# GRU over a sequence followed by a top-2 mixture-of-experts feed-forward block

A Trainium2 kernel in Tile, and a series of changes to it. Each change is traced through the code, then its result is given.

The kernel runs 256 GRU steps for eight sequences, in 16 blocks of 16 steps, with gate seeds copied into PSUM banks and the recurrent matmuls accumulated on top. Between steps it fits in the routing of the previous block, at set steps, and a paced queue of pieces: input projections for later blocks and the shared expert, which has four chunks of 256 here (`NSH` is 4, so `NSH * NF` is eight units). VectorE work for those pieces is deferred in `afterwards` and issued when a step has room for it, or earlier when `bank_of` or a consumer forces it. A tail finishes the last shared units and the routing, then gathers rows per expert tile and scatter-adds the weighted results into `out`. Engines follow the order written under `tc.manual_schedule()`, and semaphores and pool slots come from the tracked reads and writes.

## The kernel

This version passes the check below.

~~~python
from collections import deque
from contextlib import ExitStack
import concourse.bass as bass
import concourse.tile as tile
from concourse import mybir
from concourse.masks import make_identity, make_upper_triangular
from concourse._compat import with_exitstack
F32 = mybir.dt.float32
BF16 = mybir.dt.bfloat16
I32 = mybir.dt.int32
AF = mybir.ActivationFunctionType
ALU = mybir.AluOpType
AX = mybir.AxisListType
PSUM = bass.MemoryType.PSUM
P = 128
TS = 16
SC = 4
NS = 2
NH = 4
@with_exitstack
def kernel_body(
    ctx: ExitStack,
    tc: tile.TileContext,
    x: bass.AP,
    h0: bass.AP,
    w_ih: bass.AP,
    w_hh: bass.AP,
    b_ih: bass.AP,
    b_hh: bass.AP,
    w_gate: bass.AP,
    w_gate_up: bass.AP,
    w_down: bass.AP,
    w_sh_gate_up: bass.AP,
    w_sh_down: bass.AP,
    out: bass.AP,
):
    nc = tc.nc
    B, T, D = x.shape
    G3 = w_ih.shape[1]
    E = w_gate.shape[1]
    IM = w_down.shape[1]
    ISH = w_sh_down.shape[0]
    NQ = D // P
    NB = T // TS
    NSH = ISH // IM
    NF = IM // P
    assert B * TS == P and D == 512 and G3 == 3 * D and IM == 256 and ISH % IM == 0
    NTOK = B * T
    NT = (2 * NTOK - E) // P + E
    NM = NTOK // P
    NW = NQ + NF
    assert NT <= P and E * NW == 2 * 2 * 3 * NQ
    const = ctx.enter_context(tc.tile_pool(name="const", bufs=1))
    wts = ctx.enter_context(tc.tile_pool(name="wts", bufs=1))
    xpool = ctx.enter_context(tc.tile_pool(name="xpool", bufs=3))
    state = ctx.enter_context(tc.tile_pool(name="state", bufs=1))
    two = ctx.enter_context(tc.tile_pool(name="two", bufs=2))
    three = ctx.enter_context(tc.tile_pool(name="three", bufs=3))
    dram = ctx.enter_context(tc.tile_pool(name="dram", bufs=1, space=bass.MemoryType.DRAM))
    ps_gru = ctx.enter_context(tc.tile_pool(name="ps_gru", bufs=1, space=PSUM))
    ps_mm = ctx.enter_context(tc.tile_pool(name="ps_mm", bufs=3, space=PSUM))
    ps_o = ctx.enter_context(tc.tile_pool(name="ps_o", bufs=2, space=PSUM))
    ctx.enter_context(tc.manual_schedule())
    x_tiles = {}
    NG = 4
    turns = [(j, c, slice(32 * j + TS * c, 32 * j + TS * (c + 1))) for j in range(4) for c in range(2)]
    def load_x(k):
        xt = xpool.tile([P, NG, P], F32, tag="x", name=f"x_{k}")
        v = x.rearrange("(g c) t (j m) -> j c t g m", c=2, j=4)
        for j, c, ps in turns:
            nc.sync.dma_start(xt[ps], v[j, c, k * TS : (k + 1) * TS])
        x_tiles[k] = xt
    def load_x_plain(k):
        xt = xpool.tile([P, D], F32, tag="x", name=f"x_{k}")
        nc.sync.dma_start(xt, x[:, k * TS : (k + 1) * TS, :])
        x_tiles[k] = xt
    def by_state(w):
        v = w.rearrange("(j q i) n -> j i q n", j=4, i=32)
        return [(slice(32 * j, 32 * j + 32), v[j]) for j in range(4)]
    we = wts.tile([P, E, NW, D], F32, name="we")
    wih = we[:, E - 2 : E].rearrange("p e w n -> p (e w n)").rearrange("p (q n) -> p q n", q=NQ)
    whh = we[:, E - 4 : E - 2].rearrange("p e w n -> p (e w n)").rearrange("p (q n) -> p q n", q=NQ)
    bias = const.tile([P, G3], F32, name="bias")
    bias_h = we[:, 0, 0:2].rearrange("p w n -> p (w n)")
    load_x_plain(0)
    for q in range(NQ):
        if q == NQ - 1:
            nc.sync.dma_start(bias, b_ih.partition_broadcast(P))
            nc.sync.dma_start(bias_h, b_hh[0 : 2 * D].partition_broadcast(P))
        nc.sync.dma_start(wih[:, q], w_ih.rearrange("(p q) n -> q p n", q=NQ)[q])
    load_x_plain(1)
    w_hh_v = w_hh.rearrange("(q p) n -> p q n", p=P)
    for g in (0, 2, 1):
        cols = slice(g * D, (g + 1) * D)
        nc.sync.dma_start(whh[:, :, cols], w_hh_v[:, :, cols])
    load_x(2)
    h = state.tile([P, NQ, 32], F32, name="h")
    nc.vector.memset(h, 0.0)
    h0v = h0.rearrange("b (q j i) -> b j q i", q=NQ, j=4)
    for j in range(4):
        nc.scalar.dma_start(h[32 * j : 32 * j + B], h0v[:, j])
    nc.scalar.activation(const.tile([P, 1], F32, name="warm"), h[:, 0, B : B + 1], AF.Sigmoid)
    wg = wts.tile([P, NQ, 32], F32, name="wg")
    nc.vector.memset(wg, 0.0)
    wsu = [wts.tile([P, NQ, 2, IM], F32, name=f"wsu_{c}") for c in range(NSH)]
    wsd = [wts.tile([P, NF, D], F32, name=f"wsd_{c}") for c in range(NSH)]
    loads = deque()
    def load(*parts):
        def issue():
            for tile_, src in parts:
                nc.gpsimd.dma_start(tile_, src)
        loads.append(issue)
    def load_shared():
        load((wg[:, :, 0:E], w_gate.rearrange("(q p) e -> p q e", p=P)))
        up = w_sh_gate_up.rearrange("d (two c f) -> two c d f", two=2, f=IM)
        down = w_sh_down.rearrange("(c f p) n -> c p f n", p=P, f=NF)
        for c in range(NSH):
            for two_i in range(2):
                src = up[two_i, c].rearrange("(q p) f -> p q f", p=P)
                for qs in (slice(0, NQ // 2), slice(NQ // 2, NQ)):
                    load((wsu[c][:, qs, two_i, :], src[:, qs]))
            for f in range(NF):
                load((wsd[c][:, f, :], down[c][:, f, :]))
    def load_expert(e):
        for ps, src in by_state(w_gate_up[e]):
            load((we[ps, e, 0:NQ, :], src))
        for f in range(NF):
            load((we[:, e, NQ + f, :], w_down[e, f * P : (f + 1) * P, :]))
    seeds = [const.tile([P, SC, 2 * P], F32, name=f"seeds_{i}") for i in range(NS)]
    seeds_n = [const.tile([P, SC, P], F32, name=f"seeds_n_{i}") for i in range(NS)]
    seed_hn = we[:, 0, 2, 0:P]
    states = [const.tile([P, NQ, 32], F32, name=f"hT_{i}") for i in range(NH)]
    nc.vector.memset(seeds[0], 0.0)
    ident = const.tile([P, P], F32, name="ident")
    make_identity(nc, ident)
    banks = {g: ps_gru.tile([P, D], F32, name=f"ps_{g}") for g in "rnz"}
    for bank in banks.values():
        nc.tensor.matmul(
            bank[:, 0:P], seeds[0][:, 0, 0:P], seeds[0][:, 0, 0:P], start=True, stop=True
        )
    xT_of = {}
    def turn_x_plain(k):
        ps = ps_o.tile([P, NQ, P], F32, tag="po", name=f"xTp_{k}")
        xt = x_tiles.pop(k)
        for q in range(NQ):
            nc.tensor.transpose(ps[:, q, :], xt.rearrange("p (m q) -> p q m", q=NQ)[:, q], ident)
        xT_of[k] = two.tile([P, NG, NQ, 32], F32, tag="xrT", name=f"xT_{k}")
        nc.vector.tensor_copy(
            xT_of[k].rearrange("p g q s -> p q g s"), ps.rearrange("p q (g s) -> p q g s", g=NG)
        )
    turn_x_plain(0)
    for st in [seed_hn, *seeds[1:], *states]:
        nc.vector.memset(st, 0.0)
    tri = const.tile([P, P], BF16, name="tri")
    make_upper_triangular(nc, tri, val=1.0, diag=False)
    ones = const.tile([P, P], BF16, name="ones")
    nc.gpsimd.memset(ones, 1.0)
    before = const.tile([P, E, E], F32, name="before")
    upto = const.tile([P, E, E], F32, name="upto")
    nc.gpsimd.memset(before, 0.0)
    nc.gpsimd.memset(upto, 0.0)
    for e in range(E):
        if e:
            nc.gpsimd.memset(before[:, e, 0:e], 1.0)
        nc.gpsimd.memset(upto[:, e, 0 : e + 1], 1.0)
    def counting(name, n, base, step, channel):
        i = const.tile([P, n], I32, name=f"{name}_i")
        nc.gpsimd.iota(i, [[step, n]], base=base, channel_multiplier=channel)
        f = const.tile([P, n], F32, name=name)
        nc.vector.tensor_copy(f, i)
        return f
    part = counting("part", 1, 0, 0, 1)
    first_place = counting("first_place", E, 0, NTOK, 0)
    full = counting("full", NM, 0, P, 0)
    behind = counting("behind", 1, P - 1, 0, -1)
    ahead = counting("ahead", 1, 1 - P, 0, 1)
    row_of = counting("row_of", 1, 0, 0, 1)
    seq_i = const.tile([P, 1], I32, name="seq_i")
    nc.gpsimd.iota(seq_i, [[0, 1]], base=0, channel_multiplier=1)
    nc.vector.tensor_scalar(seq_i, seq_i, TS.bit_length() - 1, None, ALU.arith_shift_right)
    nc.vector.tensor_scalar(seq_i, seq_i, T - TS, None, ALU.mult)
    nc.vector.tensor_tensor(row_of, row_of, seq_i, ALU.add)
    said_0 = const.tile([P, E, 2], F32, name="said_0")
    said = [const.tile([P, 2, 2], F32, name=f"said_{i}") for i in range(1, 3)]
    sel = const.tile([P, E], F32, name="sel")
    nc.vector.tensor_reduce(
        sel, ident.rearrange("p (q x) -> p x q", q=4)[:, 0:E, :], AX.X, ALU.add
    )
    gi = const.tile([P, 4, 3, P], F32, name="gi")
    gi_dram = [
        [
            dram.tile([4, B, TS, P], F32, name=f"gid_n_{i}"),
            dram.tile([4, B, TS, 2 * P], F32, name=f"gid_rz_{i}"),
        ]
        for i in range(NB)
    ]
    b_hn = b_hh[2 * D : G3].rearrange("(q j i) -> j q i", q=NQ, j=4)
    for j in range(4):
        nc.gpsimd.dma_start(
            seed_hn[32 * j : 32 * j + B].rearrange("b (q i) -> b q i", q=NQ),
            b_hn[j].partition_broadcast(B),
        )
    for tile_ in seeds_n:
        nc.gpsimd.tensor_copy(tile_, seed_hn.unsqueeze(1).broadcast_to([P, SC, P]))
    rows = dram.tile([B, T, D], F32, name="rows")
    listed = dram.tile([E * NM + 1, P, 2], F32, name="listed")
    vacant = we[:, 1, 0].rearrange("p (l v) -> p l v", v=2)[:, 0:P]
    lanes = we[:, 1, 1, 0:P].bitcast(I32)
    nc.gpsimd.iota(lanes, [[T, B], [1, TS]], base=0, channel_multiplier=0)
    nc.vector.memset(vacant[:, :, 1], 0.0)
    nc.vector.tensor_copy(vacant[:, :, 0], lanes)
    load((listed[0 : E * NM], vacant), (listed[E * NM : E * NM + 1], vacant[0:1]))
    spare = deque()
    def for_transposes(shape, name):
        spare.rotate(-1)
        n = shape[0] * (shape[1] if len(shape) > 1 else 1)
        bank = spare[0][:, 0:n]
        return bank if len(shape) == 1 else bank.rearrange("p (a b) -> p a b", b=shape[1])
    turned_x = {}
    def transpose_x(k):
        xT = two.tile([P, NG, NQ, 32], F32, tag="xrT", name=f"xT_{k}")
        nc.vector.transpose(
            xT.rearrange("p g q s -> p (g q s)"), x_tiles.pop(k).rearrange("p g (i q) -> p g q i", q=NQ)
        )
        xT_of[k] = xT
        if k + 1 < NB:
            load_x(k + 1)
    def multiply(ps, lhs, rhs, start, stop):
        for c in range(4):
            nc.tensor.matmul(
                ps[32 * c : 32 * c + 32],
                lhs(c),
                rhs,
                start=start,
                stop=stop,
                skip_group_check=True,
            )
    def columns(t_):
        return lambda c: t_[:, 32 * c : 32 * c + 32]
    WINDOW = 1.1
    afterwards = deque()
    class Piece:
        def __init__(self, issue, end=None, parts=NQ, cost=1, size=P):
            self.issue, self.end, self.parts, self.cost, self.size = issue, end, parts, cost, size
            self.done = 0
        def left(self):
            return (self.parts - self.done) * self.cost
        def run(self, room):
            a, b = self.done, self.parts
            if room is not None:
                b = min(b, a + int(room / self.cost + 0.5))
            if b > a or self.parts == 0:
                self.issue(slice(a * self.size, b * self.size))
            self.done = b
            if b == self.parts and self.end is not None:
                self.end()
            return (b - a) * self.cost
    def matmul_piece(issue, end=None):
        return Piece(issue, end)
    def afterward(cost, work):
        item = [cost, work]
        afterwards.append(item)
        def needed():
            while item in afterwards:
                afterwards.popleft()[1]()
        return needed
    held = deque(maxlen=3)
    def bank_of(shape, name):
        if len(held) == 3:
            for needed in held[0]:
                needed()
        readers = []
        held.append(readers)
        return ps_mm.tile(shape, F32, tag="mm", name=name), readers
    def catch_up(room):
        while afterwards and (room is None or afterwards[0][0] <= room):
            cost, work = afterwards.popleft()
            work()
            if room is not None:
                room -= cost
    def project(k, g):
        box = {}
        def issue(q, cols):
            if q == 0 and cols.start == 0:
                if k in turned_x:
                    turned_x.pop(k)()
                box["ps"], box["readers"] = bank_of([P, D], f"gip_{k}_{g}")
            multiply(
                box["ps"][:, cols],
                lambda c: xT_of[k][:, c, q, :],
                wih[:, q, g * D + cols.start : g * D + cols.stop],
                start=(q == 0 and cols.start == 0),
                stop=(q == NQ - 1 and cols.stop == D),
            )
        def by_group(t_):
            return t_.rearrange("p (q j i) -> p j q i", q=NQ, j=4)
        def end():
            box["readers"].append(afterward(0.66, add_bias))
        def add_bias():
            nc.vector.tensor_tensor(
                gi[:, :, g, :].rearrange("p j (q i) -> p j q i", q=NQ),
                by_group(box["ps"]),
                by_group(bias[:, g * D : (g + 1) * D]),
                ALU.add,
            )
            if g > 0:
                to = gi_dram[k][g % 2].rearrange("j b t n -> (b t) j n")
                projected.add((k, "rzn"[g]))
                by = nc.sync if k else nc.scalar
                if g == 1:
                    by.dma_start(to.rearrange("p j (a n) -> p j a n", a=2), gi[:, :, 0:2, :])
                else:
                    by.dma_start(to, gi[:, :, 2, :])
        return [
            matmul_piece(lambda cols, q=q: issue(q, cols), end if q == NQ - 1 else None)
            for q in range(NQ)
        ]
    projected = set()
    def load_seeds(c, of="nz"):
        k, o = divmod(c * SC, TS)
        steps = slice(o, o + SC)
        for g in of:
            assert (k, g) in projected
            tile_, at_row, src = (
                (seeds_n[c % NS], B, gi_dram[k][0]) if g == "n" else (seeds[c % NS], 0, gi_dram[k][1])
            )
            for j in range(4):
                by = nc.sync if c else nc.scalar
                row = 32 * j + at_row
                by.dma_start(tile_[row : row + B], src[j, :, steps, :])
    def open_gate(n, g):
        if n >= T:
            return
        c, t = divmod(n, SC)
        if g == "n":
            src = seeds_n[c % NS][:, t]
        else:
            src = seeds[c % NS][:, t].rearrange("p (a n) -> p a n", a=2)[:, "rz".index(g)]
        nc.scalar.copy(banks[g][:, 0:P], src)
    whh_v = whh.rearrange("p q (a k j i) -> p q a j k i", a=3, k=NQ, j=4)
    hc_of = {}
    def hc_of_block(k):
        return hc_of[k // 2][:, NG * (k % 2) : NG * (k % 2) + NG]
    turned_gates = {g: state.tile([P, NQ, 32], F32, name=f"{g}T") for g in "rnz"}
    hn = state.tile([P, NQ, B], F32, name="hn")
    def step(n):
        k, t = divmod(n, TS)
        c, ts = divmod(n, SC)
        hT, new = states[n % NH], states[(n + 1) % NH][:, :, 0:B]
        for g, bank in banks.items():
            a = "rzn".index(g)
            for q in range(NQ):
                for j in range(4):
                    nc.tensor.matmul(
                        bank[32 * j : 32 * j + B, 0:P].rearrange("b (k i) -> b k i", k=NQ),
                        hT[:, q, 0:B],
                        whh_v[:, q, a, j, :],
                        start=False,
                        stop=(q == NQ - 1),
                        skip_group_check=True,
                    )
        def turned(g):
            gT = turned_gates[g]
            nc.vector.transpose(gT.rearrange("p a b -> p (a b)"), banks[g][:, 0:P])
            return gT
        r = turned("r")[:, :, 0:B]
        nc.scalar.activation(r, r, AF.Sigmoid)
        open_gate(n + 1, "r")
        nT = turned("n")
        nc.vector.tensor_tensor(r, nT[:, :, 0:B], r, ALU.mult)
        open_gate(n + 1, "n")
        nc.vector.tensor_tensor(r, nT[:, :, B : 2 * B], r, ALU.add)
        nn = r
        nc.scalar.activation(nn, nn, AF.Tanh)
        z = turned("z")[:, :, 0:B]
        nc.scalar.activation(z, z, AF.Sigmoid)
        open_gate(n + 1, "z")
        nc.vector.tensor_tensor(hn, hT[:, :, 0:B], nn, ALU.subtract)
        nc.vector.tensor_tensor(z, z, hn, ALU.mult)
        nc.vector.tensor_tensor(new, nn, z, ALU.add)
        if t == 0 and k % 2 == 0:
            hc_of[k // 2] = two.tile([P, 2 * NG, NQ, 32], F32, tag="hc", name=f"hc_{k // 2}")
        nc.scalar.copy(
            hc_of_block(k).rearrange("p g q (c t) -> p q g c t", t=TS)[:, :, :, :, t],
            new.rearrange("p q (g c) -> p q g c", c=2),
        )
    lg_of, rank_of, any_of, places_of, chosen, weight_of = {}, {}, {}, {}, {}, {}
    count = const.tile([P, E], BF16, name="count")
    def choose(k):
        hc = hc_of_block(k)
        ps = bank_of([P, P + E], f"lgp_{k}")[0]
        for q in range(NQ):
            nc.tensor.matmul(
                ps[32 * q : 32 * q + 32, 0:P], wg[:, q, :], hc[:, :, q, :], start=True, stop=True
            )
        parts = two.tile([P, P], F32, tag="parts", name=f"parts_{k}", bufs=1)
        nc.scalar.copy(parts, ps[:, 0:P])
        lg_of[k] = ps, parts
    def sum_logits(k):
        ps, parts = lg_of[k]
        multiply(ps[:, P : P + E], columns(parts), sel, start=True, stop=True)
        lg = two.tile([P, E], F32, tag="lg", name=f"lg_{k}")
        nc.scalar.copy(lg, ps[:, P : P + E])
        lg_of[k] = lg
    def order_experts(k):
        lg = lg_of[k]
        of_j = lg.unsqueeze(1).broadcast_to([P, E, E])
        of_e = lg.unsqueeze(2).broadcast_to([P, E, E])
        gt = two.tile([P, E, E], F32, tag="gt", name=f"gt_{k}", bufs=1)
        eq = two.tile([P, E, E], F32, tag="eq", name=f"eq_{k}", bufs=1)
        nc.vector.tensor_tensor(gt, of_j, of_e, ALU.is_gt)
        nc.vector.tensor_tensor(eq, of_j, of_e, ALU.is_equal)
        nc.vector.tensor_tensor(eq, eq, before, ALU.mult)
        nc.vector.tensor_tensor(gt, gt, eq, ALU.add)
        rank = two.tile([P, E], F32, tag="rank", name=f"rank_{k}")
        nc.vector.tensor_reduce(rank, gt, AX.X, ALU.add)
        rank_of[k] = rank
    def weigh(k):
        lg, rank = lg_of.pop(k), rank_of.pop(k)
        ch = two.tile([P, 2, E], F32, tag="ch", name=f"ch_{k}")
        for i in range(2):
            nc.vector.tensor_scalar(ch[:, i, :], rank, float(i), None, ALU.is_equal)
        any_ = two.tile([P, E], BF16, tag="any", name=f"any_{k}")
        nc.vector.tensor_tensor(any_, ch[:, 0, :], ch[:, 1, :], ALU.add)
        any_of[k] = any_
        gap8 = two.tile([P, E], F32, tag="gap8", name=f"gap8_{k}")
        nc.vector.tensor_tensor(gap8, ch[:, 0, :], ch[:, 1, :], ALU.subtract)
        nc.vector.tensor_tensor(gap8, gap8, lg, ALU.mult)
        gap = two.tile([P, 1], F32, tag="gap", name=f"gap_{k}")
        nc.vector.tensor_reduce(gap, gap8, AX.X, ALU.add)
        w2 = two.tile([P, 2], F32, tag="w2", name=f"w2_{k}")
        nc.scalar.activation(w2[:, 0:1], gap, AF.Sigmoid)
        nc.scalar.activation(w2[:, 1:2], gap, AF.Sigmoid, scale=-1.0)
        chosen[k] = ch
        weight_of[k] = w2
    def weigh_all(k):
        ch, w2 = chosen.pop(k), weight_of.pop(k)
        comb = said_0[:, :, 1]
        nc.vector.tensor_scalar(comb, ch[:, 0, :], w2[:, 0:1], None, ALU.mult)
        nc.vector.scalar_tensor_tensor(comb, ch[:, 1, :], w2[:, 1:2], comb, ALU.mult, ALU.add)
        nc.vector.tensor_scalar(
            said_0[:, :, 0], row_of.broadcast_to([P, E]), 0.0, None, ALU.add
        )
    def count_places(k):
        any_ = any_of[k]
        ps = bank_of([P, E], f"posp_{k}")[0]
        multiply(ps, columns(tri), any_, start=True, stop=(k == 0))
        if k:
            multiply(ps, columns(ones), count, start=False, stop=True)
        places_of[k] = ps
    def give_places(k):
        any_, ps = any_of.pop(k), places_of.pop(k)
        place = two.tile([P, E], F32, tag="place", name=f"place_{k}")
        nc.vector.tensor_tensor(place, ps, first_place, ALU.add)
        if k == 0:
            last = two.tile([P, E], F32, tag="last", name="last", bufs=1)
            nc.vector.tensor_scalar(last, any_, ahead, behind, ALU.mult, ALU.add)
            pl = two.tile([P, E], I32, tag="pl_0", name="pl_0", bufs=1)
            nc.vector.tensor_tensor(pl, place, last, ALU.add)
            nc.vector.tensor_copy(count, any_)
        else:
            ch, w2 = chosen.pop(k), weight_of.pop(k)
            nc.vector.tensor_tensor(ch, ch, place.unsqueeze(1).broadcast_to([P, 2, E]), ALU.mult)
            plf = two.tile([P, 2], F32, tag="plf", name=f"plf_{k}")
            nc.vector.tensor_reduce(plf, ch, AX.X, ALU.add)
            pl = two.tile([P, 2], I32, tag="pl", name=f"pl_{k}")
            nc.vector.tensor_copy(pl, plf)
            nc.vector.tensor_scalar(
                said[k % 2][:, :, 0], row_of.broadcast_to([P, 2]), float(k * TS), None, ALU.add
            )
            nc.vector.tensor_copy(said[k % 2][:, :, 1], w2)
            nc.vector.tensor_tensor(count, count, any_, ALU.add)
        places_of[k] = pl
    def enter(k, i):
        pl = places_of[k]
        nc.gpsimd.indirect_dma_start(
            out=listed.rearrange("r p v -> (r p) v"),
            out_offset=bass.IndirectOffsetOnAxis(ap=pl[:, i : i + 1], axis=0),
            in_=(said[k % 2] if k else said_0)[:, i, :],
            in_offset=None,
        )
    def send_rows(k):
        hr = two.tile([P, NG, P], F32, tag="y", name=f"hr_{k}")
        nc.vector.transpose(
            hr.rearrange("p g m -> p (g m)"), hc_of_block(k).rearrange("p g q s -> p (g q s)")
        )
        v = rows.rearrange("(g c) t (j m) -> j c t g m", c=2, j=4)
        for j, c, ps in turns:
            nc.sync.dma_start(v[j, c, k * TS : (k + 1) * TS], hr[ps])
    laid = {}
    def small(shape, tag, dtype=F32):
        return two.tile([P, *shape], dtype, tag=tag, name=tag, bufs=1)
    def lay_tiles(part_no):
        if part_no == 0:
            ps = bank_of([P, E], "cntp")[0]
            nc.tensor.matmul(ps, ones, count, start=True, stop=True)
            cnt = small([E], "cnt")
            nc.vector.tensor_copy(cnt, ps)
            more = small([E, NM], "parts")
            nc.vector.tensor_tensor(
                more,
                cnt.unsqueeze(2).broadcast_to([P, E, NM]),
                full.unsqueeze(1).broadcast_to([P, E, NM]),
                ALU.is_gt,
            )
            nt = small([E], "nte")
            nc.vector.tensor_reduce(nt, more, AX.X, ALU.add)
            ee = small([E, E], "ee")
            nc.vector.tensor_tensor(ee, upto, nt.unsqueeze(1).broadcast_to([P, E, E]), ALU.mult)
            cum = small([E], "cum")
            nc.vector.tensor_reduce(cum, ee, AX.X, ALU.add)
            past = small([E], "past")
            nc.vector.tensor_scalar(past, cum, part, None, ALU.is_le)
            ex = small([1], "ex")
            nc.vector.tensor_reduce(ex, past, AX.X, ALU.add)
            spread = small([NT + 1], "spread", BF16)
            nc.vector.tensor_scalar(spread[:, 0:NT], ident[:, 0:NT], ex, None, ALU.mult)
            nc.vector.tensor_tensor(spread[:, NT:], ident[:, 0:1], cum[:, E - 1 : E], ALU.mult)
            nc.vector.tensor_tensor(past, past, nt, ALU.mult)
            no = small([1], "no")
            nc.vector.tensor_reduce(no, past, AX.X, ALU.add)
            nc.vector.tensor_tensor(no, part, no, ALU.subtract)
            nc.vector.scalar_tensor_tensor(no, ex, float(NM), no, ALU.mult, ALU.add)
            at = small([1], "at", I32)
            nc.vector.tensor_scalar(at, no, float(E * NM), None, ALU.min)
            got = small([P, 2], "nT")
            nc.gpsimd.indirect_dma_start(
                out=got.rearrange("i p v -> i (p v)"),
                out_offset=None,
                in_=listed.rearrange("r p v -> r (p v)"),
                in_offset=bass.IndirectOffsetOnAxis(ap=at, axis=0),
            )
            laid.update(spread=spread, got=got)
        elif part_no == 1:
            ps = bank_of([P, NT + 1], "exp")[0]
            nc.tensor.matmul(ps, ones, laid["spread"], start=True, stop=True)
            steer = small([NT + 1], "steer", I32)
            nc.vector.tensor_scalar(steer[:, 0:NT], ps[:, 0:NT], float(E - 1), None, ALU.min)
            nc.vector.tensor_copy(steer[:, NT:], ps[:, NT:])
            laid["steer"] = steer
        else:
            ps = for_transposes([2, P], "listp")
            for v in range(2):
                nc.tensor.transpose(ps[:, v, :], laid["got"][:, :, v], ident)
            row = small([NT], "row", I32)
            nc.vector.tensor_copy(row, ps[:, 0, 0:NT])
            share = small([NT], "share")
            nc.vector.tensor_copy(share, ps[:, 1, 0:NT])
            laid.update(row=row, share=share)
    po_of = {}
    def gated(ps, act):
        nc.scalar.activation(act, ps[:, 0:IM], AF.Sigmoid)
        weighted(ps, act)
    def weighted(ps, act):
        nc.vector.tensor_tensor(act, ps[:, 0:IM], act, ALU.mult)
        nc.vector.tensor_tensor(act, ps[:, IM : 2 * IM], act, ALU.mult)
    def unit(name, box, lhs, w_up, w_down_, done, before_):
        def up(q):
            if q == 0:
                box["ps"] = bank_of([P, 2 * IM], f"gu_{name}")[0]
            nc.tensor.matmul(box["ps"], lhs(q), w_up(q), start=(q == 0), stop=(q == NQ - 1))
            if q == NQ - 1:
                up_end()
        def up_end():
            box["act"] = three.tile([P, IM], F32, tag="act", name=f"act_{name}")
            gated(box["ps"], box["act"])
        def turn():
            ps = for_transposes([NF, P], f"actTp_{name}")
            for f in range(NF):
                nc.tensor.transpose(ps[:, f, :], box["act"][:, f * P : (f + 1) * P], ident)
            actT = two.tile([P, NF, P], F32, tag="again", name=f"actT_{name}")
            nc.scalar.copy(actT, ps)
            box["actT"] = actT
        def down(f):
            done(f, box["actT"][:, f, :], w_down_(f))
        return (
            [before_],
            [lambda q=q: up(q) for q in range(NQ)],
            [turn],
            [lambda f=f: down(f) for f in range(NF)],
        )
    again, summed = {}, {}
    def load_again(k):
        again[k] = two.tile([P, D], F32, tag="again", name=f"again_{k}")
        nc.sync.dma_start(again[k], x[:, k * TS : (k + 1) * TS, :])
    def shared_unit(m, u, n):
        c, f = divmod(u, NF)
        box = {}
        def up(two_i, qs):
            if two_i == 0 and qs[0] == 0:
                box["ps"], box["readers"] = bank_of([P, 2, 2 * P], f"gu_s{u}_{m}")
            for q in qs:
                for g in range(4):
                    fs = slice(f * P + 32 * g, f * P + 32 * g + 32)
                    nc.tensor.matmul(
                        box["ps"][32 * g : 32 * g + 32, two_i, :],
                        wsu[c][:, q, two_i, fs],
                        hc_of[m][:, :, q, :],
                        start=(two_i == 0 and q == 0),
                        stop=(q == NQ - 1),
                        skip_group_check=True,
                    )
            if two_i == 1 and qs[-1] == NQ - 1:
                act = three.tile([P, 2 * P], F32, tag="act", name=f"act_s{u}_{m}")
                ps = box["ps"].rearrange("p two t -> p (two t)")
                nc.scalar.activation(act, ps[:, 0:IM], AF.Sigmoid)
                box["act"] = act
                box["gated"] = afterward(0.9, lambda: weighted(ps, act))
                box["readers"].append(box["gated"])
        def up_piece(two_i):
            return Piece(lambda qs: up(two_i, range(qs.start, qs.stop)), cost=2, size=1)
        def down(b, cols):
            k = 2 * m + b
            box["gated"]()
            if u == 0 and cols.start == 0:
                if k - 2 in summed:
                    summed.pop(k - 2)()
                po_of[k] = ps_o.tile([P, D], F32, tag="po", name=f"po_{k}")
            multiply(
                po_of[k][:, cols],
                columns(box["act"][:, b * P : (b + 1) * P]),
                wsd[c][:, f, cols],
                start=(u == 0 and cols.start == 0),
                stop=(u == n - 1 and cols.stop == D),
            )
            if u == n - 1 and cols.stop == D:
                summed[k] = afterward(0.66, lambda: add_up(k))
        def add_up(k):
            xt = again.pop(k)
            nc.vector.tensor_tensor(xt, po_of.pop(k), xt, ALU.add)
            nc.sync.dma_start(out[:, k * TS : (k + 1) * TS, :], xt)
        return (
            [up_piece(two_i) for two_i in range(2)],
            [matmul_piece(lambda cols, b=b: down(b, cols)) for b in range(2)],
        )
    xr_of = {}
    def fetch_rows(i):
        if i < NT:
            xr_of[i] = xpool.tile([P, D], F32, tag="x", name=f"xr_{i}")
            nc.gpsimd.indirect_dma_start(
                out=xr_of[i],
                out_offset=None,
                in_=rows.rearrange("b t d -> (b t) d"),
                in_offset=bass.IndirectOffsetOnAxis(ap=laid["row"][:, i : i + 1], axis=0),
            )
    def tile_unit(i):
        box = {}
        def before_():
            ps = for_transposes([NQ, P], f"xrTp_{i}")
            xr = xr_of.pop(i)
            for q in range(NQ):
                nc.tensor.transpose(ps[:, q, :], xr[:, q * P : (q + 1) * P], ident)
            xrT = two.tile([P, NQ, P], F32, tag="xrT", name=f"xrT_{i}")
            nc.scalar.copy(xrT, ps)
            box["xrT"] = xrT
            if i + 2 not in (always, always + 1):
                fetch_rows(i + 2)
        def weights(w):
            if "e" not in box:
                box["e"] = nc.values_load(
                    laid["steer"][0:1, i : i + 1],
                    engines=(mybir.EngineType.PE,),
                    min_val=0,
                    max_val=E - 1,
                )
            return we[:, bass.ds(box["e"], 1), w, :].rearrange("p o n -> p (o n)")
        def done(f, lhs, rhs):
            if f == 0:
                box["y"] = bank_of([P, D], f"yp_{i}")[0]
            nc.tensor.matmul(box["y"], lhs, rhs, start=(f == 0), stop=(f == NF - 1))
            if f == NF - 1:
                y = two.tile([P, D], F32, tag="y", name=f"y_{i}")
                nc.vector.tensor_scalar(
                    y, box["y"], laid["share"][:, i : i + 1], None, ALU.mult
                )
                nc.gpsimd.indirect_dma_start(
                    out=out.rearrange("b t d -> (b t) d"),
                    out_offset=bass.IndirectOffsetOnAxis(
                        ap=laid["row"][:, i : i + 1], axis=0
                    ),
                    in_=y,
                    in_offset=None,
                    compute_op=ALU.add,
                )
        return unit(
            f"t{i}",
            box,
            lambda q: box["xrT"][:, q, :],
            lambda q: weights(q),
            lambda f: weights(NQ + f),
            done,
            before_,
        )
    queue = deque()
    under_way = {"up": None, "turn": None}
    down_later = deque()
    def feed_shared(m, u):
        up, down = shared_unit(m, u, NSH * NF)
        queue.extend(up)
        down_later.append(down)
        if len(down_later) > 2:
            queue.extend(down_later.popleft())
    def run_tile(stages):
        last, oldest = under_way["up"], under_way["turn"]
        ups = last[1] if last else []
        for work in [
            *(stages[0] if stages else []),
            *ups[: NQ // 2],
            *(oldest[2] if oldest else []),
            *ups[NQ // 2 :],
            *(oldest[3] if oldest else []),
        ]:
            work()
        under_way.update(up=stages, turn=last)
    nc.vector.transpose(states[0].rearrange("p q b -> p (q b)"), h.rearrange("p q i -> p (q i)"))
    nc.vector.tensor_tensor(bias[:, 0 : 2 * D], bias[:, 0 : 2 * D], bias_h, ALU.add)
    first = [project(0, g) for g in range(3)]
    for q in range(NQ):
        for g in range(3):
            first[g][q].run(None)
    catch_up(None)
    load_seeds(0, "z")
    load_seeds(0, "n")
    load_shared()
    projections = deque()
    for k in range(1, NB):
        for g in range(3):
            projections.extend(project(k, g))
            if g == 1 and k + 1 < NB:
                projections.append(
                    Piece(lambda _: None, lambda k=k: turn_x_afterwards(k + 1), parts=0)
                )
    def turn_x_afterwards(k):
        turned_x[k] = afterward(1.1, lambda: transpose_x(k))
    turn_x_plain(1)
    for _ in range(NQ + NQ // 2):
        projections.popleft().run(None)
    catch_up(None)
    load_seeds(1)
    for g in banks:
        open_gate(0, g)
    for k in range(NB):
        at = {}
        def when(t, cost, busy, work):
            at.setdefault(t, []).append((cost, busy, work))
        if k > 0:
            steps_ = (
                (choose, 1, 0), (sum_logits, 0.5, 0), (order_experts, 0, 1.2), (weigh, 0, 1.0),
                (count_places, 0.5, 0), (give_places, 0, 1.2), (send_rows, 0, 0.75),
            )
            for t, (f, cost, busy) in enumerate(steps_):
                when(t, cost, busy, lambda f=f, k=k: f(k - 1))
            if k == 1:
                when(4, 0, 0.7, lambda k=k: weigh_all(k - 1))
            for i in range(2 if k > 1 else E):
                when(6 + i if k > 1 else 5 + 4 * i // 3, 0, 0, lambda k=k, i=i: enter(k - 1, i))
        if k > 1 and k % 2:
            for b in (3, 2):
                when(6, 0, 0, lambda k=k, b=b: load_again(k - b))
        if k == 2:
            for e in range(E - 4):
                load_expert(e)
        if k == NB - 1:
            for e in (E - 2, E - 1):
                load_expert(e)
        quota = 33 * NQ if k < 2 else sum(p.left() for p in projections) / max(1, NB - 1 - k)
        while projections and quota > 0:
            quota -= projections[0].left()
            queue.append(projections.popleft())
        assert k == NB - 1 or len(projections) <= 13 * (NB - 2 - k), "the next block's are made"
        if k > 1:
            half = NSH * NF // 2
            for u in range(half):
                feed_shared(k // 2 - 1, half * (k % 2) + u)
        all_of_it = sum(p.left() for p in queue)
        all_of_it += sum(cost for pieces in at.values() for cost, _, _ in pieces)
        spent = 0.0
        for t in range(TS):
            n = k * TS + t
            step(n)
            if (n + 1) % SC == 0 and n + 1 < T and (n + 1) // SC + NS - 1 < T // SC:
                load_seeds((n + 1) // SC + NS - 1)
            room = WINDOW
            for cost, busy, work in at.get(t, ()):
                work()
                spent += cost
                room -= busy
            catch_up(room)
            if loads and (k < 2 or k == NB - 1 or t % 2):
                loads.popleft()()
            due = all_of_it * (t + 1) / TS
            while queue and (queue[0].left() == 0 or due - spent >= 0.5 * queue[0].cost):
                spent += queue[0].run(due - spent)
                if queue[0].left() == 0:
                    queue.popleft()
        assert not queue
    catch_up(None)
    spare.extend(banks.values())
    k = NB - 1
    assert not loads
    for e in (E - 4, E - 3):
        load_expert(e)
    MM = NQ
    routing = [
        (0, choose), (MM, sum_logits), (2 * MM, order_experts), (2 * MM, weigh),
        (5 * MM, count_places), (5 * MM, give_places), (5 * MM, lambda k: enter(k, 0)), (5 * MM, lambda k: enter(k, 1)), (6 * MM, send_rows),
        (7 * MM, lambda k: lay_tiles(0)), (8 * MM, lambda k: load_again(k - 1)),
        (8 * MM, load_again), (14 * MM, lambda k: lay_tiles(1)),
        (22 * MM, lambda k: lay_tiles(2)),
        (22 * MM, lambda k: fetch_rows(0)), (22 * MM, lambda k: fetch_rows(1)),
    ]
    for u in range(NSH * NF):
        feed_shared(k // 2, u)
    while down_later:
        queue.extend(down_later.popleft())
    spent = 0.0
    while queue or routing:
        while routing and (spent >= routing[0][0] or not queue):
            routing.pop(0)[1](k)
        if queue:
            queue.popleft().run(None)
            spent += MM
            catch_up(None)
        if loads:
            loads.popleft()()
    assert not loads
    tiles = nc.values_load(laid["steer"][0:1, NT : NT + 1], min_val=1, max_val=NT)
    def run_tiles(first, last):
        for i in range(first, last):
            run_tile(tile_unit(i))
        for _ in range(2):
            run_tile(None)
        assert not any(under_way.values())
    always = NTOK * 2 // P + 3
    run_tiles(0, always)
    with tc.If(tiles > always):
        fetch_rows(always)
        fetch_rows(always + 1)
        run_tiles(always, NT)
_INS = [
    "x", "cond_2048", "L0_cond_W_ih", "L0_cond_W_hh", "L0_cond_b_ih", "L0_cond_b_hh",
    "L0_ffn_w_gate", "L0_ffn_w_gate_up", "L0_ffn_w_down", "L0_ffn_w_sh_gate_up", "L0_ffn_w_sh_down",
]
_OUTS = [((8, 256, 512), "float32")]
def kernel(**inputs):
    import numpy as _np
    import concourse.bacc as _bacc
    import concourse.tile as _tile
    from concourse import mybir as _mybir
    from concourse.bass_utils import run_bass_kernel_spmd as _run
    nc = _bacc.Bacc("TRN2", target_bir_lowering=False, num_devices=1)
    arrays, args = {}, []
    for name in _INS:
        a = _np.ascontiguousarray(inputs[name])
        arrays[f"in_{name}_dram"] = a
        args.append(nc.dram_tensor(f"in_{name}_dram", a.shape, _mybir.dt.from_np(a.dtype), kind="ExternalInput").ap())
    for i, (shape, dtype) in enumerate(_OUTS):
        dt = _mybir.dt.from_np(_np.dtype(dtype))
        args.append(nc.dram_tensor(f"out_{i}_dram", shape, dt, kind="ExternalOutput").ap())
    with _tile.TileContext(nc) as tc:
        kernel_body(tc, *args)
    r = _run(nc, [arrays], core_ids=[0])
    return r.results[0]["out_0_dram"]
~~~

## The check

Each version is built for the chip and then run in the instruction-level simulator with its race detector on. The run must end, and the outputs must be finite and agree with the reference within bounds. A version can fail by a data race (a PSUM bank conflict among them), a semaphore race, a deadlock, NaN or inf, wrong values, a read of memory that it has not written, or a refusal by the build. The simulator fills memory that was never written with NaN and refuses most reads of bytes that still belong to an earlier tile. Tile gives a tile its slot at its first write; tiles of one tag take their slots in the order in which the code first writes them, while other ready work may be reordered; a deadlock over slots is found when the kernel is built.

## Change 1, to the kernel above

~~~diff
--- before.py
+++ after.py
@@ -316,6 +316,7 @@
             for q in range(NQ)
         ]
     projected = set()
+    added = {}
     def load_seeds(c, of="nz"):
         k, o = divmod(c * SC, TS)
         steps = slice(o, o + SC)
@@ -341,8 +342,6 @@
     hc_of = {}
     def hc_of_block(k):
         return hc_of[k // 2][:, NG * (k % 2) : NG * (k % 2) + NG]
-    turned_gates = {g: state.tile([P, NQ, 32], F32, name=f"{g}T") for g in "rnz"}
-    hn = state.tile([P, NQ, B], F32, name="hn")
     def step(n):
         k, t = divmod(n, TS)
         c, ts = divmod(n, SC)
@@ -360,7 +359,7 @@
                         skip_group_check=True,
                     )
         def turned(g):
-            gT = turned_gates[g]
+            gT = state.tile([P, NQ, 32], F32, tag=f"{g}T", name=f"{g}T_{n}")
             nc.vector.transpose(gT.rearrange("p a b -> p (a b)"), banks[g][:, 0:P])
             return gT
         r = turned("r")[:, :, 0:B]
@@ -375,9 +374,10 @@
         z = turned("z")[:, :, 0:B]
         nc.scalar.activation(z, z, AF.Sigmoid)
         open_gate(n + 1, "z")
+        hn = state.tile([P, NQ, B], F32, tag="hn", name=f"hn_{n}")
         nc.vector.tensor_tensor(hn, hT[:, :, 0:B], nn, ALU.subtract)
-        nc.vector.tensor_tensor(z, z, hn, ALU.mult)
-        nc.vector.tensor_tensor(new, nn, z, ALU.add)
+        nc.vector.tensor_tensor(hn, z, hn, ALU.mult)
+        nc.vector.tensor_tensor(new, nn, hn, ALU.add)
         if t == 0 and k % 2 == 0:
             hc_of[k // 2] = two.tile([P, 2 * NG, NQ, 32], F32, tag="hc", name=f"hc_{k // 2}")
         nc.scalar.copy(
@@ -388,7 +388,7 @@
     count = const.tile([P, E], BF16, name="count")
     def choose(k):
         hc = hc_of_block(k)
-        ps = bank_of([P, P + E], f"lgp_{k}")[0]
+        ps = ps_mm.tile([P, P + E], F32, tag="mm", name=f"lgp_{k}")
         for q in range(NQ):
             nc.tensor.matmul(
                 ps[32 * q : 32 * q + 32, 0:P], wg[:, q, :], hc[:, :, q, :], start=True, stop=True
@@ -443,7 +443,7 @@
         )
     def count_places(k):
         any_ = any_of[k]
-        ps = bank_of([P, E], f"posp_{k}")[0]
+        ps = ps_mm.tile([P, E], F32, tag="mm", name=f"posp_{k}")
         multiply(ps, columns(tri), any_, start=True, stop=(k == 0))
         if k:
             multiply(ps, columns(ones), count, start=False, stop=True)
@@ -731,7 +731,7 @@
                     Piece(lambda _: None, lambda k=k: turn_x_afterwards(k + 1), parts=0)
                 )
     def turn_x_afterwards(k):
-        turned_x[k] = afterward(1.1, lambda: transpose_x(k))
+        turned_x[k] = afterward(0.75, lambda: transpose_x(k))
     turn_x_plain(1)
     for _ in range(NQ + NQ // 2):
         projections.popleft().run(None)
~~~

The gate tiles and `hn` become per-step `state` tiles, `choose` and `count_places` allocate from `ps_mm` directly instead of through `bank_of`, and the deferred `transpose_x` costs 0.75. Two things are to be checked: whether every deferred reader of a `ps_mm` bank is issued before a later tile takes that bank, and whether each step's `state` tiles are fully read before the next step's first write.

`ps_mm` has three slots. With `NSH` 4, block 3 queues nine projection pieces: three ending `project(7, 2)`, four of `project(8, 0)`, two of `project(8, 1)`. Shared units follow; 134 over 16 steps is 8.375 a step. The first two banks complete at t=1 and t=3, each deferring a 0.66 `add_bias`. Busy 1.2 and 1.0 leave no room at t=2 and t=3; at t=4 the 1.1 window issues only the first, and that slot goes to `posp_2`.

Later in t=4 the first shared unit's matmul needs a bank. `posp_2` is not in `held`, so `held[0]` is an old shared bank and `project(8, 0)`'s `add_bias` is not forced. `project(8, 1)` ends only in block 4, and `give_places` reads `posp_2` at t=5. TensorE stops. Step 53's matmuls are behind it, VectorE's transposes wait for them, and `add_bias` and `give_places` stand behind those transposes. No slot returns.

The `state` tags hold: every read of `rT`, `nT`, `zT` and `hn` is inside `step(n)`.

Verdict: it deadlocks.

Result: the version deadlocked.

~~~text
DeadlockException: Deadlock detected!
Tile gu_s4_0_5020 (needed by I-5021, InstMatmult from kernel.py::595) is waiting for a slot of tag 'mm' of pool 'ps_mm' (bufs=3); all of that tag's slots are held by gip_8_0_4748, gip_8_1_4933, posp_2_5005.
If the tiles on a line above must be live at the same time, raise bufs= for their tag or give some of them another tag.
  line 860, in kernel: with _tile.TileContext(nc) as tc:
~~~

## Change 2, to the kernel above

~~~diff
--- before.py
+++ after.py
@@ -341,8 +341,6 @@
     hc_of = {}
     def hc_of_block(k):
         return hc_of[k // 2][:, NG * (k % 2) : NG * (k % 2) + NG]
-    turned_gates = {g: state.tile([P, NQ, 32], F32, name=f"{g}T") for g in "rnz"}
-    hn = state.tile([P, NQ, B], F32, name="hn")
     def step(n):
         k, t = divmod(n, TS)
         c, ts = divmod(n, SC)
@@ -360,7 +358,7 @@
                         skip_group_check=True,
                     )
         def turned(g):
-            gT = turned_gates[g]
+            gT = state.tile([P, NQ, 32], F32, tag=f"{g}T", name=f"{g}T_{n}")
             nc.vector.transpose(gT.rearrange("p a b -> p (a b)"), banks[g][:, 0:P])
             return gT
         r = turned("r")[:, :, 0:B]
@@ -375,9 +373,10 @@
         z = turned("z")[:, :, 0:B]
         nc.scalar.activation(z, z, AF.Sigmoid)
         open_gate(n + 1, "z")
+        hn = state.tile([P, NQ, B], F32, tag="hn", name=f"hn_{n}")
         nc.vector.tensor_tensor(hn, hT[:, :, 0:B], nn, ALU.subtract)
-        nc.vector.tensor_tensor(z, z, hn, ALU.mult)
-        nc.vector.tensor_tensor(new, nn, z, ALU.add)
+        nc.vector.tensor_tensor(hn, z, hn, ALU.mult)
+        nc.vector.tensor_tensor(new, nn, hn, ALU.add)
         if t == 0 and k % 2 == 0:
             hc_of[k // 2] = two.tile([P, 2 * NG, NQ, 32], F32, tag="hc", name=f"hc_{k // 2}")
         nc.scalar.copy(
@@ -731,7 +730,7 @@
                     Piece(lambda _: None, lambda k=k: turn_x_afterwards(k + 1), parts=0)
                 )
     def turn_x_afterwards(k):
-        turned_x[k] = afterward(1.1, lambda: transpose_x(k))
+        turned_x[k] = afterward(0.75, lambda: transpose_x(k))
     turn_x_plain(1)
     for _ in range(NQ + NQ // 2):
         projections.popleft().run(None)
~~~

The gate tiles and `hn` become per-step tagged tiles of the one-buffer `state` pool, the last product goes into `hn`, and the deferred `transpose_x` is costed at 0.75. Two things are to be checked: whether every reader of a step's `state` tiles is issued before the next step first writes that tag, and whether `transpose_x` takes an `xrT` slot whose readers are all issued.

The tags `rT`, `nT`, `zT` and `hn` have one slot each. In `step(n)` the r tile is last read by `nc.vector.tensor_tensor(new, nn, hn, ALU.add)`, since `nn = r`; `hn` is last read by the same line, z by the product into `hn`, and n by the add of its columns `B : 2 * B`. `open_gate` writes only the banks, and the history copy reads `new`, which lies in `states`. Step n+1's first writes are traced after all of these, so each waits only on work already issued.

`transpose_x(k + 1)` is deferred once `project(k, 1)` has run. `xrT` has two slots, holding `xT` of k-1 and k. `projections` and `queue` are first in, first out, so all twelve pieces of k-1 have run and that slot has no reader left to issue. The new cost moves nothing: a step's room is 1.1 or at most 0.4, and 0.44 or less after another item. So 0.75 fits only where 1.1 did, and the 0.35 it leaves admits none of 0.66, 0.75 or 0.9.

Verdict: it passes the check.

Result: the version passed the check.

## Change 3, to the kernel above

~~~diff
--- before.py
+++ after.py
@@ -133,11 +133,12 @@
     nc.vector.memset(seeds[0], 0.0)
     ident = const.tile([P, P], F32, name="ident")
     make_identity(nc, ident)
-    banks = {g: ps_gru.tile([P, D], F32, name=f"ps_{g}") for g in "rnz"}
+    banks = {g: ps_gru.tile([P, D], F32, name=f"ps_{g}") for g in ("rn", "z", "x")}
     for bank in banks.values():
         nc.tensor.matmul(
-            bank[:, 0:P], seeds[0][:, 0, 0:P], seeds[0][:, 0, 0:P], start=True, stop=True
-        )
+            bank[:, 0 : 2 * P], seeds[0][:, 0, 0:P], seeds[0][:, 0], start=True, stop=True
+        )
+    gate_of = {"r": banks["rn"][:, 0:P], "n": banks["rn"][:, P : 2 * P], "z": banks["z"][:, 0:P]}
     xT_of = {}
     def turn_x_plain(k):
         ps = ps_o.tile([P, NQ, P], F32, tag="po", name=f"xTp_{k}")
@@ -284,7 +285,7 @@
             if q == 0 and cols.start == 0:
                 if k in turned_x:
                     turned_x.pop(k)()
-                box["ps"], box["readers"] = bank_of([P, D], f"gip_{k}_{g}")
+                box["ps"], _ = bank_of([P, D], f"gip_{k}_{g}")
             multiply(
                 box["ps"][:, cols],
                 lambda c: xT_of[k][:, c, q, :],
@@ -295,14 +296,13 @@
         def by_group(t_):
             return t_.rearrange("p (q j i) -> p j q i", q=NQ, j=4)
         def end():
-            box["readers"].append(afterward(0.66, add_bias))
-        def add_bias():
-            nc.vector.tensor_tensor(
-                gi[:, :, g, :].rearrange("p j (q i) -> p j q i", q=NQ),
-                by_group(box["ps"]),
-                by_group(bias[:, g * D : (g + 1) * D]),
-                ALU.add,
-            )
+            to_gi = gi[:, :, g, :].rearrange("p j (q i) -> p j q i", q=NQ)
+            bias_g = by_group(bias[:, g * D : (g + 1) * D])
+            if k == 0:
+                nc.vector.tensor_tensor(to_gi, by_group(box["ps"]), bias_g, ALU.add)
+            else:
+                nc.scalar.copy(to_gi, by_group(box["ps"]))
+                nc.gpsimd.tensor_tensor(to_gi, to_gi, bias_g, ALU.add)
             if g > 0:
                 to = gi_dram[k][g % 2].rearrange("j b t n -> (b t) j n")
                 projected.add((k, "rzn"[g]))
@@ -336,39 +336,41 @@
             src = seeds_n[c % NS][:, t]
         else:
             src = seeds[c % NS][:, t].rearrange("p (a n) -> p a n", a=2)[:, "rz".index(g)]
-        nc.scalar.copy(banks[g][:, 0:P], src)
-    whh_v = whh.rearrange("p q (a k j i) -> p q a j k i", a=3, k=NQ, j=4)
+        nc.scalar.copy(gate_of[g], src)
+    whh_v = whh.rearrange("p q (a k j i) -> p q j a k i", a=3, k=NQ, j=4)
     hc_of = {}
     def hc_of_block(k):
         return hc_of[k // 2][:, NG * (k % 2) : NG * (k % 2) + NG]
     turned_gates = {g: state.tile([P, NQ, 32], F32, name=f"{g}T") for g in "rnz"}
     hn = state.tile([P, NQ, B], F32, name="hn")
+    last_hn = state.tile([P, 1], F32, name="last_hn")
     def step(n):
         k, t = divmod(n, TS)
         c, ts = divmod(n, SC)
         hT, new = states[n % NH], states[(n + 1) % NH][:, :, 0:B]
-        for g, bank in banks.items():
-            a = "rzn".index(g)
+        for g, gates in (("rn", slice(0, 3, 2)), ("z", slice(1, 2))):
+            n_ = len(g)
             for q in range(NQ):
                 for j in range(4):
                     nc.tensor.matmul(
-                        bank[32 * j : 32 * j + B, 0:P].rearrange("b (k i) -> b k i", k=NQ),
+                        banks[g][32 * j : 32 * j + B, 0 : n_ * P].rearrange(
+                            "b (a k i) -> b a k i", a=n_, k=NQ
+                        ),
                         hT[:, q, 0:B],
-                        whh_v[:, q, a, j, :],
+                        whh_v[:, q, j, gates],
                         start=False,
                         stop=(q == NQ - 1),
                         skip_group_check=True,
                     )
         def turned(g):
             gT = turned_gates[g]
-            nc.vector.transpose(gT.rearrange("p a b -> p (a b)"), banks[g][:, 0:P])
+            nc.vector.transpose(gT.rearrange("p a b -> p (a b)"), gate_of[g])
             return gT
-        r = turned("r")[:, :, 0:B]
+        r, nT = turned("r")[:, :, 0:B], turned("n")
         nc.scalar.activation(r, r, AF.Sigmoid)
         open_gate(n + 1, "r")
-        nT = turned("n")
+        open_gate(n + 1, "n")
         nc.vector.tensor_tensor(r, nT[:, :, 0:B], r, ALU.mult)
-        open_gate(n + 1, "n")
         nc.vector.tensor_tensor(r, nT[:, :, B : 2 * B], r, ALU.add)
         nn = r
         nc.scalar.activation(nn, nn, AF.Tanh)
@@ -376,6 +378,7 @@
         nc.scalar.activation(z, z, AF.Sigmoid)
         open_gate(n + 1, "z")
         nc.vector.tensor_tensor(hn, hT[:, :, 0:B], nn, ALU.subtract)
+        nc.gpsimd.tensor_copy(last_hn, hn[:, 0, 0:1])
         nc.vector.tensor_tensor(z, z, hn, ALU.mult)
         nc.vector.tensor_tensor(new, nn, z, ALU.add)
         if t == 0 and k % 2 == 0:
@@ -726,7 +729,7 @@
     for k in range(1, NB):
         for g in range(3):
             projections.extend(project(k, g))
-            if g == 1 and k + 1 < NB:
+            if g == 0 and k + 1 < NB:
                 projections.append(
                     Piece(lambda _: None, lambda k=k: turn_x_afterwards(k + 1), parts=0)
                 )
@@ -737,7 +740,7 @@
         projections.popleft().run(None)
     catch_up(None)
     load_seeds(1)
-    for g in banks:
+    for g in gate_of:
         open_gate(0, g)
     for k in range(NB):
         at = {}
~~~

Gates r and n now share bank `ps_rn` and its matmuls, later projections add bias through ScalarE and GpSimd without deferral, and each `turn_x_afterwards` piece is queued earlier. Two things are to be checked: whether every matmul into `ps_rn` accumulates onto the seeds `open_gate` left for both gates, and whether each early `transpose_x` takes an `xrT` slot with no reader still to issue.

The opening matmul on `ps_rn` writes `bank[:, 0 : 2 * P]` with `start=True` on all 128 partitions, so the written bits of columns 0 to 255 are set in all four quadrants. `open_gate` puts the r seed in columns 0 to 127 and the n seed in 128 to 255 through ScalarE; the Trainium skill's PSUM page states that such writes change no bits. Until the step loop ends, only `start=False` matmuls reach this bank, so both halves add onto their seeds. `slice(0, 3, 2)` picks weight gates 0 and 2, which are r and n in that order. Both transposes are traced before the two copies for step n+1, and those before its matmuls, so tracked dependencies keep read, seed, accumulate.

The turn piece for k+1 now follows `project(k, 0)`. `xrT` has two slots. `xT` of k-1 is read only by the twelve pieces of `project(k-1, ...)`, all run earlier, block 0's directly and the others in first-in, first-out order, so its slot is free to take. `xT` of k keeps the other slot while g=1 and g=2 finish.

Verdict: it passes the check.

Result: the version passed the check.

## Change 4, on top of change 2

~~~diff
--- before.py
+++ after.py
@@ -817,8 +817,7 @@
         while routing and (spent >= routing[0][0] or not queue):
             routing.pop(0)[1](k)
         if queue:
-            queue.popleft().run(None)
-            spent += MM
+            spent += queue.popleft().run(None)
             catch_up(None)
         if loads:
             loads.popleft()()
~~~

In the tail loop, `spent` now grows by the cost that `run` returns for each piece instead of by a fixed `MM`. Two things are to be checked: whether the `add_up` calls that read the two older `again` tiles are issued before the tail's `load_again` calls take their slots, and whether each `ps_mm` bank taken by a routing step has had all its readers issued.

The tag `again` has two slots, filled in block 15 for k = 12 and 13. Their readers are `add_up(12)` and `add_up(13)`, deferred by the two down pieces of unit (6, n-1). The tail's queue holds two up pieces, two down pieces of (6, n-2), two up pieces, then those two. `run` returns 8 for an up piece (four parts of cost 2) and 4 for a down piece, so `spent` goes 8, 16, 20, 24, 32. At 32, which is `8 * MM`, `load_again(k - 1)` is issued after five pieces; the readers belong to the seventh and eighth.

That load waits on the sync queue for a slot. Each slot is released only after `nc.sync.dma_start(out[:, k * TS : (k + 1) * TS, :], xt)` in `add_up`, which stands behind the load on the same queue. The load needs the store, and the store needs the load.

The `ps_mm` banks hold: `catch_up(None)` after each piece issues all deferred readers, and a routing bank shares the three slots with at most one unfinished unit.

Verdict: it deadlocks.

Result: the version deadlocked.

~~~text
DeadlockException: Deadlock detected!
Tile again_14_23248 (needed by I-23249, InstDMACopy from kernel.py::584) is waiting for a slot of tag 'again' of pool 'two' (bufs=2); all of that tag's slots are held by again_12_22331, again_13_22333.
If the tiles on a line above must be live at the same time, raise bufs= for their tag or give some of them another tag.
  line 858, in kernel: with _tile.TileContext(nc) as tc:
~~~

## Change 5, on top of change 3

~~~diff
--- before.py
+++ after.py
@@ -121,11 +121,15 @@
                     load((wsu[c][:, qs, two_i, :], src[:, qs]))
             for f in range(NF):
                 load((wsd[c][:, f, :], down[c][:, f, :]))
-    def load_expert(e):
+    def load_up(e):
         for ps, src in by_state(w_gate_up[e]):
             load((we[ps, e, 0:NQ, :], src))
+    def load_down(e):
         for f in range(NF):
             load((we[:, e, NQ + f, :], w_down[e, f * P : (f + 1) * P, :]))
+    def load_expert(e):
+        load_up(e)
+        load_down(e)
     seeds = [const.tile([P, SC, 2 * P], F32, name=f"seeds_{i}") for i in range(NS)]
     seeds_n = [const.tile([P, SC, P], F32, name=f"seeds_n_{i}") for i in range(NS)]
     seed_hn = we[:, 0, 2, 0:P]
@@ -239,6 +243,7 @@
     def columns(t_):
         return lambda c: t_[:, 32 * c : 32 * c + 32]
     WINDOW = 1.1
+    PER_STEP = 2 * NQ
     afterwards = deque()
     class Piece:
         def __init__(self, issue, end=None, parts=NQ, cost=1, size=P):
@@ -249,7 +254,7 @@
         def run(self, room):
             a, b = self.done, self.parts
             if room is not None:
-                b = min(b, a + int(room / self.cost + 0.5))
+                b = min(b, a + int(room / self.cost))
             if b > a or self.parts == 0:
                 self.issue(slice(a * self.size, b * self.size))
             self.done = b
@@ -339,6 +344,12 @@
         nc.scalar.copy(gate_of[g], src)
     whh_v = whh.rearrange("p q (a k j i) -> p q j a k i", a=3, k=NQ, j=4)
     hc_of = {}
+    def new_hc(m):
+        if m % 3 == 2:
+            return we[:, 3, NQ:NW].rearrange("p w n -> p (w n)").rearrange(
+                "p (g q s) -> p g q s", g=2 * NG, q=NQ
+            )
+        return two.tile([P, 2 * NG, NQ, 32], F32, tag="hc", name=f"hc_{m}")
     def hc_of_block(k):
         return hc_of[k // 2][:, NG * (k % 2) : NG * (k % 2) + NG]
     turned_gates = {g: state.tile([P, NQ, 32], F32, name=f"{g}T") for g in "rnz"}
@@ -382,7 +393,7 @@
         nc.vector.tensor_tensor(z, z, hn, ALU.mult)
         nc.vector.tensor_tensor(new, nn, z, ALU.add)
         if t == 0 and k % 2 == 0:
-            hc_of[k // 2] = two.tile([P, 2 * NG, NQ, 32], F32, tag="hc", name=f"hc_{k // 2}")
+            hc_of[k // 2] = new_hc(k // 2)
         nc.scalar.copy(
             hc_of_block(k).rearrange("p g q (c t) -> p q g c t", t=TS)[:, :, :, :, t],
             new.rearrange("p q (g c) -> p q g c", c=2),
@@ -742,6 +753,7 @@
     load_seeds(1)
     for g in gate_of:
         open_gate(0, g)
+    due = spent = 0.0
     for k in range(NB):
         at = {}
         def when(t, cost, busy, work):
@@ -751,19 +763,22 @@
                 (choose, 1, 0), (sum_logits, 0.5, 0), (order_experts, 0, 1.2), (weigh, 0, 1.0),
                 (count_places, 0.5, 0), (give_places, 0, 1.2), (send_rows, 0, 0.75),
             )
+            late = int(k == 1)
             for t, (f, cost, busy) in enumerate(steps_):
-                when(t, cost, busy, lambda f=f, k=k: f(k - 1))
+                when(t + late, cost, busy, lambda f=f, k=k: f(k - 1))
             if k == 1:
-                when(4, 0, 0.7, lambda k=k: weigh_all(k - 1))
+                when(5, 0, 0.7, lambda k=k: weigh_all(k - 1))
             for i in range(2 if k > 1 else E):
-                when(6 + i if k > 1 else 5 + 4 * i // 3, 0, 0, lambda k=k, i=i: enter(k - 1, i))
+                when(6 + i if k > 1 else 6 + 9 * i // 7, 0, 0, lambda k=k, i=i: enter(k - 1, i))
         if k > 1 and k % 2:
             for b in (3, 2):
                 when(6, 0, 0, lambda k=k, b=b: load_again(k - b))
         if k == 2:
-            for e in range(E - 4):
+            for e in range(3):
                 load_expert(e)
+            load_up(3)
         if k == NB - 1:
+            load_down(3)
             for e in (E - 2, E - 1):
                 load_expert(e)
         quota = 33 * NQ if k < 2 else sum(p.left() for p in projections) / max(1, NB - 1 - k)
@@ -775,15 +790,13 @@
             half = NSH * NF // 2
             for u in range(half):
                 feed_shared(k // 2 - 1, half * (k % 2) + u)
-        all_of_it = sum(p.left() for p in queue)
-        all_of_it += sum(cost for pieces in at.values() for cost, _, _ in pieces)
-        spent = 0.0
         for t in range(TS):
             n = k * TS + t
             step(n)
             if (n + 1) % SC == 0 and n + 1 < T and (n + 1) // SC + NS - 1 < T // SC:
                 load_seeds((n + 1) // SC + NS - 1)
             room = WINDOW
+            print('STEP',k,t,[round(c,2) for c,_ in afterwards],'left',sum(p.left() for p in queue),'proj',len(projections),'d-s',due-spent)
             for cost, busy, work in at.get(t, ()):
                 work()
                 spent += cost
@@ -791,12 +804,13 @@
             catch_up(room)
             if loads and (k < 2 or k == NB - 1 or t % 2):
                 loads.popleft()()
-            due = all_of_it * (t + 1) / TS
-            while queue and (queue[0].left() == 0 or due - spent >= 0.5 * queue[0].cost):
+            due += PER_STEP
+            while queue and (queue[0].left() == 0 or due - spent >= queue[0].cost):
                 spent += queue[0].run(due - spent)
                 if queue[0].left() == 0:
                     queue.popleft()
-        assert not queue
+            if not queue:
+                spent = due
     catch_up(None)
     spare.extend(banks.values())
     k = NB - 1
~~~

Pacing becomes a fixed `PER_STEP` with work carried between blocks, every third `hc` buffer lives in `we`, expert 3's load is split, and a trace print is added. Two things are to be checked: whether `add_up` has been issued for the older `again` tiles before the tail's `load_again` calls reuse their slots, and whether `projected` holds every entry `load_seeds` asserts when it is called.

`PER_STEP` allows 16 * 8 = 128 per block. With `NSH` 4, the carried cost is 4 after block 0, 10 after block 1 and 0 after block 2. Blocks 3 to 6 bring 36 + 96 + 2, blocks 7 to 14 bring 32 + 96 + 2, and block 15 brings 98. The carried cost is 24, then 40, then 10: one part of an up piece and two down pieces, three pieces in all.

The tail appends two up, two down and two up pieces, then the two down pieces that defer `add_up(12)` and `add_up(13)`; these are now tenth and eleventh. `load_again(k - 1)` is issued at `8 * MM`, after eight. Both `again` slots are still held. The load waits on the sync queue, and the stores in `add_up` that release the slots stand behind it there, so neither moves.

`projected` holds. The tightest entries, z and n of block 15, are asserted at t=11 of block 14. Their 32 stand behind 38 carried and 2 of routing, so they end at 72, t=8. The print emits no instruction.

Verdict: it deadlocks.

Result: the version deadlocked.

~~~text
DeadlockException: Deadlock detected!
Tile again_14_18315 (needed by I-18316, InstDMACopy from kernel.py::599) is waiting for a slot of tag 'again' of pool 'two' (bufs=2); all of that tag's slots are held by again_12_17513, again_13_17515.
If the tiles on a line above must be live at the same time, raise bufs= for their tag or give some of them another tag.
  line 877, in kernel: with _tile.TileContext(nc) as tc:
~~~

## Change 6, on top of change 3

~~~diff
--- before.py
+++ after.py
@@ -121,11 +121,15 @@
                     load((wsu[c][:, qs, two_i, :], src[:, qs]))
             for f in range(NF):
                 load((wsd[c][:, f, :], down[c][:, f, :]))
-    def load_expert(e):
+    def load_up(e):
         for ps, src in by_state(w_gate_up[e]):
             load((we[ps, e, 0:NQ, :], src))
+    def load_down(e):
         for f in range(NF):
             load((we[:, e, NQ + f, :], w_down[e, f * P : (f + 1) * P, :]))
+    def load_expert(e):
+        load_up(e)
+        load_down(e)
     seeds = [const.tile([P, SC, 2 * P], F32, name=f"seeds_{i}") for i in range(NS)]
     seeds_n = [const.tile([P, SC, P], F32, name=f"seeds_n_{i}") for i in range(NS)]
     seed_hn = we[:, 0, 2, 0:P]
@@ -239,6 +243,7 @@
     def columns(t_):
         return lambda c: t_[:, 32 * c : 32 * c + 32]
     WINDOW = 1.1
+    PER_STEP = 2 * NQ
     afterwards = deque()
     class Piece:
         def __init__(self, issue, end=None, parts=NQ, cost=1, size=P):
@@ -249,7 +254,7 @@
         def run(self, room):
             a, b = self.done, self.parts
             if room is not None:
-                b = min(b, a + int(room / self.cost + 0.5))
+                b = min(b, a + int(room / self.cost))
             if b > a or self.parts == 0:
                 self.issue(slice(a * self.size, b * self.size))
             self.done = b
@@ -339,6 +344,12 @@
         nc.scalar.copy(gate_of[g], src)
     whh_v = whh.rearrange("p q (a k j i) -> p q j a k i", a=3, k=NQ, j=4)
     hc_of = {}
+    def new_hc(m):
+        if m % 3 == 2:
+            return we[:, 3, NQ:NW].rearrange("p w n -> p (w n)").rearrange(
+                "p (g q s) -> p g q s", g=2 * NG, q=NQ
+            )
+        return two.tile([P, 2 * NG, NQ, 32], F32, tag="hc", name=f"hc_{m}")
     def hc_of_block(k):
         return hc_of[k // 2][:, NG * (k % 2) : NG * (k % 2) + NG]
     turned_gates = {g: state.tile([P, NQ, 32], F32, name=f"{g}T") for g in "rnz"}
@@ -382,7 +393,7 @@
         nc.vector.tensor_tensor(z, z, hn, ALU.mult)
         nc.vector.tensor_tensor(new, nn, z, ALU.add)
         if t == 0 and k % 2 == 0:
-            hc_of[k // 2] = two.tile([P, 2 * NG, NQ, 32], F32, tag="hc", name=f"hc_{k // 2}")
+            hc_of[k // 2] = new_hc(k // 2)
         nc.scalar.copy(
             hc_of_block(k).rearrange("p g q (c t) -> p q g c t", t=TS)[:, :, :, :, t],
             new.rearrange("p q (g c) -> p q g c", c=2),
@@ -742,6 +753,7 @@
     load_seeds(1)
     for g in gate_of:
         open_gate(0, g)
+    due = spent = 0.0
     for k in range(NB):
         at = {}
         def when(t, cost, busy, work):
@@ -751,19 +763,22 @@
                 (choose, 1, 0), (sum_logits, 0.5, 0), (order_experts, 0, 1.2), (weigh, 0, 1.0),
                 (count_places, 0.5, 0), (give_places, 0, 1.2), (send_rows, 0, 0.75),
             )
+            late = int(k == 1)
             for t, (f, cost, busy) in enumerate(steps_):
-                when(t, cost, busy, lambda f=f, k=k: f(k - 1))
+                when(t + late, cost, busy, lambda f=f, k=k: f(k - 1))
             if k == 1:
-                when(4, 0, 0.7, lambda k=k: weigh_all(k - 1))
+                when(5, 0, 0.7, lambda k=k: weigh_all(k - 1))
             for i in range(2 if k > 1 else E):
-                when(6 + i if k > 1 else 5 + 4 * i // 3, 0, 0, lambda k=k, i=i: enter(k - 1, i))
+                when(6 + i if k > 1 else 6 + 9 * i // 7, 0, 0, lambda k=k, i=i: enter(k - 1, i))
         if k > 1 and k % 2:
             for b in (3, 2):
                 when(6, 0, 0, lambda k=k, b=b: load_again(k - b))
         if k == 2:
-            for e in range(E - 4):
+            for e in range(3):
                 load_expert(e)
+            load_up(3)
         if k == NB - 1:
+            load_down(3)
             for e in (E - 2, E - 1):
                 load_expert(e)
         quota = 33 * NQ if k < 2 else sum(p.left() for p in projections) / max(1, NB - 1 - k)
@@ -775,9 +790,6 @@
             half = NSH * NF // 2
             for u in range(half):
                 feed_shared(k // 2 - 1, half * (k % 2) + u)
-        all_of_it = sum(p.left() for p in queue)
-        all_of_it += sum(cost for pieces in at.values() for cost, _, _ in pieces)
-        spent = 0.0
         for t in range(TS):
             n = k * TS + t
             step(n)
@@ -791,12 +803,13 @@
             catch_up(room)
             if loads and (k < 2 or k == NB - 1 or t % 2):
                 loads.popleft()()
-            due = all_of_it * (t + 1) / TS
-            while queue and (queue[0].left() == 0 or due - spent >= 0.5 * queue[0].cost):
+            due += PER_STEP
+            while queue and (queue[0].left() == 0 or due - spent >= queue[0].cost):
                 spent += queue[0].run(due - spent)
                 if queue[0].left() == 0:
                     queue.popleft()
-        assert not queue
+            if not queue:
+                spent = due
     catch_up(None)
     spare.extend(banks.values())
     k = NB - 1
@@ -804,11 +817,12 @@
     for e in (E - 4, E - 3):
         load_expert(e)
     MM = NQ
+    behind_them = (8 + len(queue)) * MM
     routing = [
         (0, choose), (MM, sum_logits), (2 * MM, order_experts), (2 * MM, weigh),
         (5 * MM, count_places), (5 * MM, give_places), (5 * MM, lambda k: enter(k, 0)), (5 * MM, lambda k: enter(k, 1)), (6 * MM, send_rows),
-        (7 * MM, lambda k: lay_tiles(0)), (8 * MM, lambda k: load_again(k - 1)),
-        (8 * MM, load_again), (14 * MM, lambda k: lay_tiles(1)),
+        (7 * MM, lambda k: lay_tiles(0)), (behind_them, lambda k: load_again(k - 1)),
+        (behind_them, load_again), (14 * MM, lambda k: lay_tiles(1)),
         (22 * MM, lambda k: lay_tiles(2)),
         (22 * MM, lambda k: fetch_rows(0)), (22 * MM, lambda k: fetch_rows(1)),
     ]
~~~

Pacing becomes a fixed `PER_STEP` with work carried between blocks, every third `hc` buffer lives in `we`, expert 3's load is split, and the tail's `load_again` calls wait for `behind_them`. Two things are to be checked: whether `projected` holds every entry `load_seeds` asserts when called, and whether every `load_again` follows the `add_up` that reads the `again` slot it takes.

`load_seeds` first asks for block k+1 at t=11 of block k. Block 0 starts with 28 of cost left for block 1, done at t=3. With `NSH` 4, the work exceeds 128 a block in blocks 3 to 14, and the carried cost reaches 38 before block 14. That block's last eight projections cost 32 and give z and n of block 15; with 2 of routing they end at 72, t=8, and `end` records them at once.

An odd block k reuses the `again` slots of k-5 and k-4 at t=6. Their last down pieces are queued in block k-1. The latest case is block 14: 38 + 32 + 48 + 2 = 120, so t=14; one `add_up` fits the window at t=15, the other at t=0 of block 15, both before t=6. In the tail, `down_later` puts the readers' pieces seventh and eighth behind the pieces left over. `behind_them` counts `8 + len(queue)` pieces at `MM` each, and `catch_up(None)` issues each sum after its piece. Both slots are therefore released by issued work when the two loads come. Carried up pieces also read `hc` late, but each `hc` buffer now comes round after three pairs of blocks: pair m's units are fed in blocks 2m+2 and 2m+3, their carried part ends in block 2m+4, and the buffer is rewritten from block 2m+6.

Verdict: it passes the check.

Result: the version passed the check.
